# A change to a kernel

A Trainium2 kernel in raw Bass. Each change is traced through the code before it is run; then its result is given, and at the end why.

## The inputs

From the reference program:

~~~python
kernel_name = 'mk_conv_seq_d1_conv_nchw128_1b53e5'
~~~

The reference program's inputs, by name, type and shape:

~~~text
x: float32 [16, 128, 64, 64]
L0_conv_fc1_w: float32 [256, 128]
L0_conv_fc1_b: float32 [256]
L0_conv_dw_w: float32 [256, 1, 3, 3]
L0_conv_dw_b: float32 [256]
L0_conv_in_proj_w: float32 [512, 256]
L0_conv_in_proj_b: float32 [512]
L0_conv_x_proj_w: float32 [2, 48, 256]
L0_conv_dt_proj_w: float32 [2, 256, 16]
L0_conv_dt_proj_b: float32 [2, 256]
L0_conv_A_log: float32 [2, 256, 16]
L0_conv_Ds: float32 [2, 256]
L0_conv_out_norm_w: float32 [256]
L0_conv_out_norm_b: float32 [256]
L0_conv_out_proj_w: float32 [256, 256]
L0_conv_out_proj_b: float32 [256]
L0_conv_norm_w: float32 [256]
L0_conv_norm_b: float32 [256]
L0_conv_fc2_w: float32 [128, 256]
L0_conv_fc2_b: float32 [128]
~~~

## The kernel

This version passes the check below. Parts that the changes do not touch are left out, as marked.

~~~python
from contextlib import ExitStack
import numpy as np
import concourse.bass as bass
from concourse import mybir
ALU = mybir.AluOpType
ACT = mybir.ActivationFunctionType
F32 = mybir.dt.float32
BF16 = mybir.dt.bfloat16
IMAGES, DIM, H, W = 16, 128, 64, 64
P = 128
INNER, STATES, RANK, DIRS = 256, 16, 16, 2
HALVES = INNER // P
TOKENS = H * W
WIN = 512
WINS = TOKENS // WIN
BLOCKS = WIN // P
HALF = WIN // 2
PRES = TOKENS // HALF
ROWS = HALF // W
STEPS = DIRS * WINS
TAPS = 9
PARTS = 3
SPREAD = PARTS * STATES
C_AT, DT_AT = 64, 96
LOW = DT_AT + RANK
EPS = 1e-6
RING = 4
LAG = 3
CONV_SLOTS = range(7, 12)
CONV_CUTS = (0, 5, 10, 14, 17, 20)
C_PAIRS = 4
C_RING = 2 * C_PAIRS
LN_EXP_SET = "natural_log_exp_and_others"
SILU_SET = "silu_and_others"
class Step:
    def __init__(self, b, k, w, parity, first_image, last_image):
# ... lines 37 to 41 left out
        self.last = last_image and k == 1 and w0 == WINS - 1
        self.pre = not last_image
        self.pre_index = (b + 1) * PRES + k * WINS + w
# ... lines 45 to 57 left out
        if k == 1:
            self.post1 = w0 is None or w0 >= 1
            self.post2 = w0 is None or w0 >= 2
            self.p1 = b * WINS + w - 1
            self.p2 = b * WINS + w - 2
            self.p1_window, self.p2_window = w * -1 + WINS, w * -1 + (WINS + 1)
        else:
            self.post1 = w0 == 0 and not first_image
            self.post2 = w0 in (0, 1) and not first_image
            self.p1 = b * WINS - 1
            self.p1_window = 0
            self.p2 = b * WINS - 2 + w
            self.p2_window = 1 - w if w0 in (0, 1) else 0
def walk(engine, do_step):
    def image(b, first, last):
        for k in range(DIRS):
            head = WINS if first and k == 1 else 2
            for w in range(head):
                do_step(Step(b, k, w, w % 2, first, last))
            if head < WINS:
                with engine.Fori(1, WINS // 2 - 1) as j:
                    for par in range(2):
                        do_step(Step(b, k, 2 * j + par, par, first, last))
                for w in range(WINS - 2, WINS):
                    do_step(Step(b, k, w, w % 2, first, last))
    image(0, True, False)
    with engine.Fori(1, IMAGES - 1) as b:
        image(b, False, False)
    image(IMAGES - 1, False, True)
def blocks_of(window):
    if isinstance(window, int):
        return slice(window * BLOCKS, (window + 1) * BLOCKS)
    return bass.ds(window * BLOCKS, BLOCKS)
def wait(engine, sem, value):
    if isinstance(value, int) and value <= 0:
        return
    engine.wait_ge(sem, value)
def build(nc, d):
    ctx = ExitStack()
    with ctx:
        def sb(name, shape, dt=F32):
            return ctx.enter_context(nc.sbuf_tensor(name, shape, dt))
        def ps(name, shape):
            return ctx.enter_context(nc.psum_tensor(name, shape, F32))
        def sem(name):
            return ctx.enter_context(nc.semaphore(name))
        x_flat = d["x"].rearrange("b c h w -> b c (h w)")
        out_flat = d["out"].rearrange("b c h w -> b c (h w)")
        c_dram = nc.dram_tensor("c_scratch", (2, STATES, WIN), F32, kind="Internal").ap()
        xi_dram = nc.dram_tensor("xi_scratch", (IMAGES, P, HALVES, TOKENS), F32, kind="Internal").ap()
        z_dram = nc.dram_tensor("z_scratch", (IMAGES, P, HALVES, TOKENS), F32, kind="Internal").ap()
        ident = sb("ident", [P, P])
        select = sb("select", [SPREAD, STATES, P], BF16)
        minus = sb("minus", [SPREAD, 2, LOW], BF16)
        conv_w = sb("conv_w", [P, TAPS, INNER])
        edge_w = sb("edge_w", [TAPS + 1, INNER])
        in_w = sb("in_w", [P, HALVES, 2 * INNER])
        in_b = sb("in_b", [P, 2, HALVES])
# ... lines 116 to 119 left out
        A = sb("A", [P, DIRS, HALVES, STATES])
        D = sb("D", [P, DIRS, HALVES])
        D_sum = sb("D_sum", [P, HALVES])
        norm1_w = sb("norm1_w", [P, HALVES])
        norm1_b = sb("norm1_b", [P, HALVES])
        norm2_w = sb("norm2_w", [P, HALVES])
        norm2_b = sb("norm2_b", [P, HALVES])
        out_w = sb("out_w", [P, HALVES, INNER])
        out_b = sb("out_b", [1, INNER])
        fc2_w = sb("fc2_w", [P, HALVES, DIM])
        fc2_b = sb("fc2_b", [P, 1])
        minus_half = sb("minus_half", [P, BLOCKS])
        x_halo = sb("x_halo", [P, ROWS + 2, W + 2])
        edge_rows = sb("edge_rows", [TAPS + 1, HALF])
        hidden = sb("hidden", [P, HALVES, HALF])
        xi_out = sb("xi_out", [P, HALVES, HALF])
        z_out = sb("z_out", [P, HALVES, HALF])
        xi = [sb(f"xi{i}", [P, HALVES, WIN]) for i in range(2)]
        dt = [sb(f"dt{i}", [P, HALVES, WIN]) for i in range(2)]
        dtx = [sb(f"dtx{i}", [P, HALVES, WIN]) for i in range(2)]
        parts = [sb(f"parts{i}", [SPREAD, WIN], BF16) for i in range(2)]
        part_high = sb("part_high", [SPREAD, WIN], BF16)
        part_mid = sb("part_mid", [SPREAD, WIN], BF16)
# ... lines 143 to 152 left out
        yt = sb("yt", [P, BLOCKS, INNER])
        gated = sb("gated", [P, HALVES, WIN])
        z_in = sb("z_in", [P, HALVES, WIN])
        o = sb("o", [P, BLOCKS, INNER])
        o_t = sb("o_t", [P, HALVES, WIN])
# ... lines 158 to 165 left out
        minus_f32 = y0[0:SPREAD, STATES:STATES + 2, 0:LOW]
        dw_all = h[:, :, :, :].rearrange("p a b c -> p (a b c)")[:, 0:TAPS * INNER].rearrange("p (a b) -> p a b", a=TAPS)
        fc1_t = decay[:, 0, 0, 0:INNER]
        edge_scale = decay[0:TAPS + 1, 1, 0, 0:INNER]
        fc2_b_in = c_rows[:, 0, 0:1]
        b_bank = [ps(f"b_bank{i}", [P, WIN]) for i in range(2)]
        u_bank = [ps(f"u_bank{a}", [P, WIN]) for a in range(HALVES)]
        y_bank = ps("y_bank", [P, BLOCKS, INNER])
        post_bank = ps("post_bank", [P, WIN])
        pre_bank = ps("pre_bank", [P, WIN])
        z_banks = [post_bank, pre_bank]
        s_const = sem("constants_loaded")
        s_setup_dve = sem("setup_vector")
        s_setup_act = sem("setup_scalar")
        s_setup_pe = sem("setup_tensor")
        s_halo = sem("halo_loaded")
        s_xi_in = sem("xi_window_loaded")
        s_z_in = sem("z_window_loaded")
        s_x_in = sem("x_window_loaded")
        s_xi_st = sem("xi_stored")
        s_z_st = sem("z_stored")
        s_out_st = sem("output_stored")
        s_b = sem("b_broadcast")
        s_cst = sem("c_stored")
        s_c = [sem(f"c_pair{i}_loaded") for i in range(C_PAIRS)]
# ... lines 191 to 215 left out
        s_conv = sem("conv_ready")
# ... lines 217 to 228 left out
        s_g = sem("norm1_affine_done")
        s_gz = sem("gated_ready")
# ... lines 231 to 236 left out
        constants = [
            (ident[:, :], d["ident"]),
            (select_f32, d["select"].rearrange("r (j p) -> r j p", p=P)),
            (minus_f32, d["minus"].rearrange("r (i m) -> r i m", m=LOW)),
            (dw_all, d["dw_rep"].rearrange("p (t n) -> p t n", t=TAPS)),
            (fc1_t, d["fc1_t"]),
            (edge_w[:, :], d["edge_w"]),
            (edge_scale, d["edge_scale"]),
            (in_w[:, :, :], d["in_w_t"].rearrange("(a p) n -> p a n", p=P)),
# ... lines 246 to 248 left out
            (norm1_w[:, :], d["norm1_w"]),
            (norm1_b[:, :], d["norm1_b"]),
            (norm2_w[:, :], d["norm2_w"]),
            (norm2_b[:, :], d["norm2_b"]),
            (out_w[:, :, :], d["out_w_t"].rearrange("(a p) n -> p a n", p=P)),
            (out_b[:, :], d["out_b"]),
            (fc2_w[:, :, :], d["fc2_w_t"].rearrange("(a p) n -> p a n", p=P)),
            (fc2_b_in, d["fc2_b"]),
        ]
        SETUP_DVE = 9
        block = ctx.enter_context(nc.Block())
        @block.sync
        def _(sp):
            for where, what in constants:
                sp.dma_start(where, what).then_inc(s_const, 16)
            def ahead(*values):
                for v in values:
                    if isinstance(v, bass.AP):
                        sp.lower_ap_dma(v)
                    elif not isinstance(v, int):
                        sp.lower_val(v)
            def load_pre(q, b, hw):
                top, bottom = hw == 0, hw == PRES - 1
                inner = x_halo[:, :, 1:W + 1]
                if top:
                    pieces = [(0, 1, None), (1, ROWS + 2, 0)]
                elif bottom:
                    pieces = [(ROWS + 1, ROWS + 2, None), (0, ROWS + 1, hw * ROWS - 1)]
                else:
                    pieces = [(0, 2, hw * ROWS - 1), (2, ROWS + 2, hw * ROWS + 1)]
                src = [d["zero_row"].rearrange("p (r w) -> p r w", r=1) if row is None
                       else d["x"][b, :, row:row + hi - lo, :] for lo, hi, row in pieces]
                ahead(q, *src)
                wait(sp, s_conv, q)
                if isinstance(q, int) and q == 0:
                    sp.wait_ge(s_setup_dve, SETUP_DVE)
                for (lo, hi, _), rows in zip(pieces, src):
                    sp.dma_start(inner[:, lo:hi, :], rows).then_inc(s_halo, 16)
                sp.dma_start(edge_rows[:, :], d["edge_rows"][hw]).then_inc(s_halo, 16)
            def store_pre(q, b, hw):
                tok = slice(hw * HALF, (hw + 1) * HALF)
                xi_to, z_to = xi_dram[b, :, :, tok], z_dram[b, :, :, tok]
                ahead(q + 1, xi_to, z_to)
                wait(sp, s_xia, q + 1)
                sp.dma_start(xi_to, xi_out[:, :, :]).then_inc(s_xi_st, 16)
                wait(sp, s_za, q + 1)
                sp.dma_start(z_to, z_out[:, :, :]).then_inc(s_z_st, 16)
            def load_window(s1, b, k, win, par, skips=0):
                src = xi_dram[b, :, :, win * WIN:(win + 1) * WIN]
                stored = 16 * (b * PRES + 2 * win + 2)
                ahead(skips, stored, s1 - 1, 2 * s1, 2 * (s1 - 1), src)
                wait(sp, s_skip, skips)
                wait(sp, s_xi_st, stored)
                wait(sp, s_dtx, 2 * (s1 - 1))
                wait(sp, s_low, s1 - 1)
                wait(sp, s_lin, 2 * s1)
                sp.dma_start(xi[par][:, :, :], src).then_inc(s_xi_in, 16)
                sp.dma_start(low_w[:, :, :], d["low_w"][k].rearrange("(a p) n -> p a n", p=P)).then_inc(s_xi_in, 16)
                sp.dma_start(dt_w[DT_AT:LOW, :], d["dt_w_t"][k]).then_inc(s_xi_in, 16)
                sp.dma_start(dt_b[:, :], d["dt_b"][k]).then_inc(s_xi_in, 16)
            def load_z(p, b, win):
                src = z_dram[b, :, :, win * WIN:(win + 1) * WIN]
                stored = 16 * (b * PRES + 2 * win + 2)
                ahead(2 * p, stored, src)
                wait(sp, s_gz, 2 * p)
                wait(sp, s_z_st, stored)
                sp.dma_start(z_in[:, :, :], src).then_inc(s_z_in, 16)
            def load_x(p, b, win):
                src = x_flat[b, :, win * WIN:(win + 1) * WIN]
                ahead(p, src)
                wait(sp, s_res, p)
                sp.dma_start(x_in[:, :], src).then_inc(s_x_in, 16)
            def store_out(p, b, win):
                to = out_flat[b, :, win * WIN:(win + 1) * WIN]
                ahead(p + 1, to)
                wait(sp, s_res, p + 1)
                sp.dma_start(to, result[:, :]).then_inc(s_out_st, 16)
            load_pre(0, 0, 0)
            for hw in range(PRES):
                if hw + 1 < PRES:
                    load_pre(hw + 1, 0, hw + 1)
                store_pre(hw, 0, hw)
            load_window(0, 0, 0, 0, 0)
            def image(b, first, last):
                for i in range(STEPS):
                    k, w = divmod(i, WINS)
                    s = b * STEPS + i
                    q = (b + 1) * PRES + i
                    skips = b * WINS + max(0, i - WINS)
                    if i + 1 < STEPS:
                        k1, w1 = divmod(i + 1, WINS)
                        load_window(s + 1, b, k1, w1 if k1 == 0 else WINS - 1 - w1, (i + 1) % 2, skips)
                    elif not last:
                        load_window(s + 1, b + 1, 0, 0, 0, skips)
                    if k == 1 and w >= 1:
                        load_z(b * WINS + w - 1, b, WINS - w)
                    if k == 1 and w >= 2:
                        load_x(b * WINS + w - 2, b, WINS + 1 - w)
                    if not first and i == 0:
                        load_z(b * WINS - 1, b - 1, 0)
                    if not first and i < 2:
                        load_x(b * WINS - 2 + i, b - 1, 1 - i)
                    if not last:
                        load_pre(q, b + 1, i)
                    if i == 0:
                        if not first:
                            store_pre(q - 1, b, PRES - 1)
                    elif not last:
                        store_pre(q - 1, b + 1, i - 1)
                    if k == 1 and w >= 2:
                        store_out(b * WINS + w - 2, b, WINS + 1 - w)
                    if not first and i < 2:
                        store_out(b * WINS - 2 + i, b - 1, 1 - i)
            image(0, True, False)
            with sp.Fori(1, IMAGES - 1) as b:
                image(b, False, False)
            image(IMAGES - 1, False, True)
            end = IMAGES * WINS
            load_z(end - 1, IMAGES - 1, 0)
            for p in (end - 2, end - 1):
                load_x(p, IMAGES - 1, end - 1 - p)
                store_out(p, IMAGES - 1, end - 1 - p)
            sp.wait_ge(s_xi_st, 16 * IMAGES * PRES)
            sp.wait_ge(s_z_st, 16 * IMAGES * PRES)
            sp.wait_ge(s_out_st, 16 * end)
        @block.tensor
        def _(pe):
            mm = nc.tensor.matmul
            def turn(out, in_, start):
                return mm(out, in_, ident[:, :], is_transpose=True, start=start, stop=True, skip_group_check=True)
            pe.wait_ge(s_const, 16 * len(constants))
            for a in range(HALVES):
                last = mm(post_bank[:, 0:1], fc2_w[:, a, :], norm2_b[:, a:a + 1], start=(a == 0), stop=(a == HALVES - 1))
            last.then_inc(s_setup_pe, 1)
            def conv(q, lo, hi, bank=pre_bank):
                for i in range(lo, hi):
                    a, tap = divmod(i, TAPS + 1)
                    out = bank[:, a * HALF:(a + 1) * HALF]
                    if tap < TAPS:
                        dy, dx = divmod(tap, 3)
                        last = mm(out, conv_w[:, tap, a * P:(a + 1) * P], x_halo[:, dy:dy + ROWS, dx:dx + W],
                                  start=(tap == 0), stop=False)
                    else:
                        last = mm(out, edge_w[:, a * P:(a + 1) * P], edge_rows[:, :], start=False, stop=True)
                if hi == HALVES * (TAPS + 1):
                    last.then_inc(s_conv, 1)
            def in_proj(bank, base, a, done):
                out = bank[:, a * HALF:(a + 1) * HALF]
                cols = slice(base + a * P, base + (a + 1) * P)
                for c in range(HALVES):
                    last = mm(out, in_w[:, c, cols], hidden[:, c, :], start=(c == 0), stop=(c == HALVES - 1))
                if a == HALVES - 1:
                    last.then_inc(done, 1)
            def low_ranks(s1, par):
                pe.wait_ge(s_xi_in, 64 * (s1 + 1))
                for c in range(HALVES):
                    last = mm(pre_bank[0:LOW, :], low_w[:, c, :], xi[par][:, c, :], start=(c == 0), stop=(c == HALVES - 1))
                last.then_inc(s_low, 1)
            def subtract(s1, i):
                if i == 0:
                    pe.wait_ge(s_lowr, s1 + 1)
                    pe.wait_ge(s_high, s1 + 1)
                else:
                    pe.wait_ge(s_mid, s1 + 1)
                part = part_high if i == 0 else part_mid
                mm(pre_bank[0:LOW, :], minus[:, i, :], part[:, :], start=False, stop=True,
                   skip_group_check=True).then_inc(s_sub, 1)
            def dt_proj(s1, a):
                if a == 0:
                    pe.wait_ge(s_parts, s1 + 1)
                else:
                    pe.wait_ge(s_lin, 2 * s1 + 1)
                mm(pre_bank[:, :], dt_w[DT_AT:LOW, a * P:(a + 1) * P], low_rows[DT_AT:LOW, :],
                   start=True, stop=True).then_inc(s_dtp, 1)
            def spread_b(s, n, par):
                if n == 0:
                    pe.wait_ge(s_parts, s + 1)
                wait(pe, s_u0, s * STATES + n - 1)
                mm(b_bank[n % 2][:, :], select[:, n, :], parts[par][:, :], start=True, stop=True).then_inc(s_b, 1)
            def add_y(s, n, left, st):
                pe.wait_ge(s_hc, s * STATES + n + 1)
                if n == 0:
                    if left == 0:
                        pe.wait_ge(s_y0, st.kept_before + 1)
                    elif left == 1:
                        pe.wait_ge(s_yt, st.p1 + 1)
                for a in range(HALVES):
                    for j in range(BLOCKS):
                        last = turn(y_bank[:, j, a * P:(a + 1) * P], hc[:, n % RING, a, j * P:(j + 1) * P],
                                    start=(n == 0 and a == 0 and j % 2 == 0))
                last.then_inc(s_y, 1)
            def add_skip(count):
                pe.wait_ge(s_skip, count)
                for a in range(HALVES):
                    for j in range(BLOCKS):
                        last = turn(y_bank[:, j, a * P:(a + 1) * P], skip[:, a, j * P:(j + 1) * P], start=False)
                last.then_inc(s_skip_y, 1)
            def turn1(p, a):
                if a == 0:
                    pe.wait_ge(s_norm[0], p + 1)
                else:
                    pe.wait_ge(s_g, 2 * p + 1)
                for j in range(BLOCKS):
                    last = turn(post_bank[:, j * P:(j + 1) * P], yt[:, j, a * P:(a + 1) * P], start=True)
                last.then_inc(s_t1, 1)
            def out_proj(p, j):
                if j == 0:
                    pe.wait_ge(s_gz, 2 * p + 2)
                if j == 2:
                    pe.wait_ge(s_o, 2 * p + 1)
                out = post_bank[:, j % 2 * INNER:(j % 2 + 1) * INNER]
                for c in range(HALVES):
                    mm(out, gated[:, c, j * P:(j + 1) * P], out_w[:, c, :], start=(c == 0), stop=False)
                last = mm(out, ones[:, :], out_b[:, :], start=False, stop=True)
                if j % 2 == 1:
                    last.then_inc(s_op, 1)
            def turn2(p, a):
                if a == 0:
                    pe.wait_ge(s_norm[1], p + 1)
                else:
                    pe.wait_ge(s_ot, 2 * p + 1)
                for j in range(BLOCKS):
                    last = turn(post_bank[:, j * P:(j + 1) * P], o[:, j, a * P:(a + 1) * P], start=True)
                last.then_inc(s_t2, 1)
            def fc2(p):
                pe.wait_ge(s_ot, 2 * p + 2)
                for c in range(HALVES):
                    last = mm(post_bank[:, :], fc2_w[:, c, :], o_t[:, c, :], start=(c == 0), stop=(c == HALVES - 1))
                last.then_inc(s_fc2, 1)
            pe.wait_ge(s_setup_dve, SETUP_DVE)
            pe.wait_ge(s_setup_act, 3)
            def conv_alone(q, par):
                pe.wait_ge(s_halo, 48 * (q + 1))
                wait(pe, s_hid, q - 1)
                conv(q, 0, HALVES * (TAPS + 1), u_bank[par])
            def pre_alone(q, par):
                if not isinstance(q, int) or q + 1 < PRES:
                    conv_alone(q + 1, 1 - par)
                pe.wait_ge(s_hid, q + 1)
                wait(pe, s_xia, q - 1)
                wait(pe, s_za, q - 1)
                for a in range(HALVES):
                    in_proj(b_bank[par], 0, a, s_xip)
                for a in range(HALVES):
                    in_proj(z_banks[par], INNER, a, s_zp)
            conv_alone(0, 0)
            pre_alone(0, 0)
            pre_alone(1, 1)
            with pe.Fori(1, PRES // 2 - 1) as i:
                pre_alone(2 * i, 0)
                pre_alone(2 * i + 1, 1)
            pre_alone(PRES - 2, 0)
            pre_alone(PRES - 1, 1)
            pe.wait_ge(s_xia, PRES)
            pe.wait_ge(s_za, PRES)
            low_ranks(0, 0)
            subtract(0, 0)
# ... lines 506 to 509 left out
            def step(st):
                s, par, nxt = st.s, st.parity, 1 - st.parity
                for n in range(STATES):
# ... lines 513 to 516 left out
                    if not st.last:
                        if n == 1:
                            if st.finish:
                                pe.wait_ge(s_xia, st.pre_index)
                            low_ranks(s + 1, nxt)
                        if n in (2, 3):
                            subtract(s + 1, n - 2)
                        if n in (4, 5):
                            dt_proj(s + 1, n - 4)
                    if n == 3 and st.post2:
                        out_proj(st.p2, 1)
                    if n >= LAG:
                        add_y(s, n - LAG, st.left, st)
                    elif not st.first:
                        add_y(s - 1, STATES - LAG + n, None, st)
                    if n == 6 and st.k == 1:
                        add_skip(st.b * WINS + st.w + 1)
                    if st.pre:
                        if n == CONV_SLOTS[0]:
                            pe.wait_ge(s_halo, 48 * (st.pre_index + 1))
                            pe.wait_ge(s_lin, 2 * (s + 1) + 2)
                        if n in CONV_SLOTS:
                            i = n - CONV_SLOTS[0]
                            conv(st.pre_index, CONV_CUTS[i], CONV_CUTS[i + 1])
                        if n == 13:
                            pe.wait_ge(s_hid, st.pre_index + 1)
                        if n in (13, 14):
                            in_proj(pre_bank, 0, n - 13, s_xip)
                    if st.post2:
                        if n == 2:
                            if st.finish:
                                pe.wait_ge(s_za, st.pre_index)
                            out_proj(st.p2, 0)
                        if n in (4, 5):
                            out_proj(st.p2, n - 2)
                        if n == 10:
                            pe.wait_ge(s_o, 2 * st.p2 + 2)
                            turn2(st.p2, 0)
                        if n == 11:
                            turn2(st.p2, 1)
                        if n == 12:
                            fc2(st.p2)
                    if st.post1:
                        if n == 13:
                            if st.post2:
                                pe.wait_ge(s_res, st.p2 + 1)
                            elif st.finish:
                                pe.wait_ge(s_za, st.pre_index)
                            turn1(st.p1, 0)
                        if n == 14:
                            turn1(st.p1, 1)
                    if st.pre and n == 15:
                        if st.post1:
                            pe.wait_ge(s_g, 2 * st.p1 + 2)
                        elif st.post2:
                            pe.wait_ge(s_res, st.p2 + 1)
                        wait(pe, s_za, st.pre_index)
                        for a in range(HALVES):
                            in_proj(post_bank, INNER, a, s_zp)
# ... lines 576 to 592 left out
        def _(act):
# ... lines 594 to 598 left out
            nc.scalar.copy(minus[:, :, :], minus_f32).then_inc(s_setup_act, 1)
            def silu_in(to, bank, k, done):
                for a in range(HALVES):
                    last = run(to[:, a, :], bank[:, a * HALF:(a + 1) * HALF], ACT.Silu, bias=in_b[:, k, a:a + 1])
                last.then_inc(done, 1)
            def silu_hidden(q, bank=pre_bank):
                act.wait_ge(s_conv, q + 1)
                wait(act, s_zp, q)
                run(hidden[:, :, :], bank[:, :].rearrange("p (a n) -> p a n", a=HALVES), ACT.Silu).then_inc(s_hid, 1)
            def silu_xi_z(q, xi_bank=pre_bank, z_bank=post_bank):
                act.wait_ge(s_xip, q + 1)
                wait(act, s_xi_st, 16 * q)
                silu_in(xi_out, xi_bank, 0, s_xia)
                act.wait_ge(s_zp, q + 1)
                wait(act, s_z_st, 16 * q)
                silu_in(z_out, z_bank, 1, s_za)
            def split_high(s1, par):
                act.wait_ge(s_low, s1 + 1)
                wait(act, s_cst, 16 * s1)
                wait(act, s_dtp, 2 * s1)
                nc.scalar.copy(low_rows[C_AT:LOW, :], pre_bank[C_AT:LOW, :]).then_inc(s_lowr, 1)
                wait(act, s_sub, 2 * s1)
                nc.scalar.copy(part_high[:, :], pre_bank[0:SPREAD, :]).then_inc(s_high, 1)
                act.wait_ge(s_lowr, s1 + 1)
                for i in range(C_PAIRS):
                    wait(act, s_c[i], 32 * (s1 - 1))
                nc.scalar.dma_start(c_dram[par], low_rows[C_AT:C_AT + STATES, :]).then_inc(s_cst, 16)
            def split_mid(s1):
                act.wait_ge(s_sub, 2 * s1 + 1)
                nc.scalar.copy(part_mid[:, :], pre_bank[0:SPREAD, :]).then_inc(s_mid, 1)
            def split_low(s1, par):
                act.wait_ge(s_sub, 2 * s1 + 2)
                nc.scalar.copy(parts[par][:, :], pre_bank[0:SPREAD, :]).then_inc(s_parts, 1)
            def load_c(s1, par, m):
                act.wait_ge(s_cst, 16 * (s1 + 1))
                wait(act, s_hc, s1 * STATES + 2 * m + 2 - C_RING)
                at = 2 * (m % C_PAIRS)
                src = c_dram[par:par + 1, 2 * m:2 * m + 2, :].broadcast_to((P, 2, WIN))
                nc.scalar.dma_start(c_rows[:, at:at + 2, :], src).then_inc(s_c[m % C_PAIRS], 16)
            def dt_linear(s1, a):
                act.wait_ge(s_dtp, 2 * s1 + a + 1)
                if a == 0:
                    wait(act, s_dt, s1)
                run(dt_exp[:, a, :], pre_bank[:, :], ACT.Abs, bias=dt_b[:, a:a + 1]).then_inc(s_abs, 1)
                run(dt_lin[:, a, :], pre_bank[:, :], ACT.Relu, bias=dt_b[:, a:a + 1]).then_inc(s_lin, 1)
            def dt_softplus(s1):
                act.wait_ge(s_abs, 2 * s1 + 2)
                run(dt_exp[:, :, :], dt_exp[:, :, :], ACT.Exp, scale=-1.0).then_inc(s_e, 1)
                act.wait_ge(s_e, s1 + 1)
                run(dt_exp[:, :, :], dt_exp[:, :, :], ACT.Ln, bias=1.0).then_inc(s_ln, 1)
            def decays(st, n):
                s = st.s
                if n == 0:
                    act.wait_ge(s_dt, s + 1)
                wait(act, s_h, s * STATES + n - RING + 1)
                for a in range(HALVES):
                    last = run(decay[:, n % RING, a, :], dt[st.parity][:, a, :], ACT.Exp, scale=A[:, st.k, a, n:n + 1])
                last.then_inc(s_decay, 1)
            def affine1(p, a):
                act.wait_ge(s_t1, 2 * p + a + 1)
                run(gated[:, a, :], post_bank[:, :], ACT.Identity, bias=norm1_b[:, a:a + 1],
                    scale=norm1_w[:, a:a + 1]).then_inc(s_g, 1)
            def copy_o(p, a):
                act.wait_ge(s_op, 2 * p + a + 1)
                nc.scalar.copy(o[:, 2 * a:2 * a + 2, :], post_bank[:, :].rearrange("p (j n) -> p j n", j=2)).then_inc(s_o, 1)
            def copy_ot(p, a):
                act.wait_ge(s_t2, 2 * p + a + 1)
                if a == 0:
                    wait(act, s_fc2, p)
                nc.scalar.copy(o_t[:, a, :], post_bank[:, :]).then_inc(s_ot, 1)
            def normalize(i, buf, p):
                act.wait_ge(s_shift[i], p + 1)
                for j in range(BLOCKS):
                    last = run(buf[:, j, :], buf[:, j, :], ACT.Identity, bias=shift[i][:, j:j + 1], scale=rstd[i][:, j:j + 1])
                last.then_inc(s_norm[i], 1)
# ... lines 674 to 683 left out
            nc.scalar.preload_act_table_set(LN_EXP_SET)
            act.wait_ge(s_setup_dve, SETUP_DVE)
            split_high(0, 0)
            split_mid(0)
# ... lines 688 to 692 left out
            def step(st):
# ... lines 694 to 696 left out
                for n in range(STATES):
# ... lines 698 to 734 left out
                    if st.post2:
# ... lines 736 to 739 left out
                        if n == 11:
                            copy_ot(st.p2, 1)
                    if st.post1 and n == 8:
                        normalize(0, yt, st.p1)
                    if st.pre and n == 12:
                        nc.scalar.preload_act_table_set(SILU_SET)
                        silu_hidden(st.pre_index)
                        nc.scalar.preload_act_table_set(LN_EXP_SET)
                    if st.post1 and n in (13, 14):
                        affine1(st.p1, n - 13)
            walk(act, step)
            end = IMAGES * WINS
# ... lines 752 to 756 left out
                copy_o(p, 0)
                copy_o(p, 1)
                normalize(1, o, p)
                copy_ot(p, 0)
                copy_ot(p, 1)
        @block.vector
        def _(dve):
            V = nc.vector
            dve.wait_ge(s_const, 16 * len(constants))
            V.memset(x_halo[:, :, :], 0.0).then_inc(s_setup_dve, 1)
            V.memset(ones[:, :], 1.0).then_inc(s_setup_dve, 1)
            V.memset(minus_half[:, :], -0.5).then_inc(s_setup_dve, 1)
            V.tensor_tensor(conv_w[:, :, :], dw_all, fc1_t.rearrange("p (t n) -> p t n", t=1).broadcast_to((P, TAPS, INNER)),
                            ALU.mult).then_inc(s_setup_dve, 1)
            V.tensor_tensor(edge_w[:, :], edge_w[:, :], edge_scale, ALU.mult).then_inc(s_setup_dve, 1)
            V.tensor_tensor(D_sum[:, :], D[:, 0, :], D[:, 1, :], ALU.add).then_inc(s_setup_dve, 1)
            dve.wait_ge(s_setup_act, 1)
            V.tensor_scalar(A[:, :, :, :], A[:, :, :, :], -1.0, None, ALU.mult).then_inc(s_setup_dve, 1)
            dve.wait_ge(s_setup_pe, 1)
            V.tensor_tensor(fc2_b[:, :], post_bank[:, 0:1], fc2_b_in, ALU.add).then_inc(s_setup_dve, 1)
            V.tensor_tensor(fc2_w[:, :, :], fc2_w[:, :, :],
                            norm2_w[:, :].rearrange("p (a n) -> p a n", n=1).broadcast_to((P, HALVES, DIM)),
                            ALU.mult).then_inc(s_setup_dve, 1)
            dve.wait_ge(s_setup_dve, SETUP_DVE)
            def dt_sum(s1, par):
                dve.wait_ge(s_ln, s1 + 1)
                dve.wait_ge(s_lin, 2 * s1 + 2)
                V.tensor_tensor(dt[par][:, :, :], dt_exp[:, :, :], dt_lin[:, :, :], ALU.add).then_inc(s_dt, 1)
            def norm_stats(i, src, p):
                for j in range(BLOCKS):
                    V.bn_stats(stats[i][:, j, :], src[:, j, :]).then_inc(s_stat[i], 1)
            def norm_moments(i, p):
                dve.wait_ge(s_stat[i], BLOCKS * (p + 1))
                V.memset(var_eps[i][:, :], EPS).then_inc(s_ve[i], 1)
                for j in range(BLOCKS):
                    V.bn_aggr(moments[i][:, j, :], stats[i][:, j, :]).then_inc(s_mom[i], 1)
            def norm_var(i, p):
                dve.wait_ge(s_ve[i], 2 * p + 1)
                dve.wait_ge(s_mom[i], BLOCKS * (p + 1))
                V.tensor_tensor(var_eps[i][:, :], var_eps[i][:, :], moments[i][:, :, 1], ALU.add).then_inc(s_ve[i], 1)
            def norm_shift(i, p):
                dve.wait_ge(s_rstd[i], p + 1)
                wait(dve, s_norm[i], p)
                V.scalar_tensor_tensor(out=shift[i][:, :], in0=moments[i][:, :, 0], scalar=-1.0, in1=rstd[i][:, :],
                                       op0=ALU.mult, op1=ALU.mult).then_inc(s_shift[i], 1)
            def total_y(s, p, window):
                dve.wait_ge(s_y, s * STATES)
                dve.wait_ge(s_skip_y, p + 1)
                wait(dve, s_t1, 2 * p)
                dve.wait_ge(s_y0, p + 1)
                V.tensor_tensor(yt[:, :, :], y_bank[:, :, :], y0[:, blocks_of(window), :],
                                ALU.add).then_inc(s_yt, 1)
            def finish_out(p):
                dve.wait_ge(s_fc2, p + 1)
                dve.wait_ge(s_x_in, 16 * (p + 1))
                wait(dve, s_out_st, 16 * p)
                V.scalar_tensor_tensor(out=result[:, :], in0=post_bank[:, :], scalar=fc2_b[:, 0:1], in1=x_in[:, :],
                                       op0=ALU.add, op1=ALU.add).then_inc(s_res, 1)
            dt_sum(0, 0)
            def step(st):
# ... lines 817 to 819 left out
                def make_u(n, a, done):
                    V.tensor_tensor(u_bank[a][:, :], dtx[par][:, a, :], b_bank[n % 2][:, :], ALU.mult).then_inc(done, 1)
                def scan(n, a, done):
                    V.tensor_tensor_scan(h[:, n % RING, a, way], decay[:, n % RING, a, way], u_bank[a][:, way],
                                         0.0 if st.static_w == 0 else carry[:, n, a:a + 1],
                                         ALU.mult, ALU.add).then_inc(done, 1)
                def keep_carry(n, step_of):
                    dve.wait_ge(s_h, step_of * STATES + n + 1)
                    V.tensor_copy(carry[:, n - RING + 1:n + 1, :], h[:, :, :, end]).then_inc(s_carry, 1)
                kept = s * (STATES // RING - 1) + (st.b * DIRS + k) * (WINS - 1) + st.w
                for n in range(STATES):
# ... lines 831 to 861 left out
                    if st.post1:
                        if n == 2:
                            total_y(s, st.p1, st.p1_window)
                        if n == 4:
                            dve.wait_ge(s_yt, st.p1 + 1)
                            norm_stats(0, yt, st.p1)
                        if n == 5:
                            norm_var(0, st.p1)
                    if st.post2:
                        if n == 6:
                            dve.wait_ge(s_o, 2 * st.p2 + 2)
                            norm_stats(1, o, st.p2)
                        if n == 7:
                            norm_var(1, st.p2)
                        if n == 12:
                            finish_out(st.p2)
            walk(dve, step)
            end = IMAGES * WINS
# ... lines 880 to 889 left out
                norm_var(1, p)
                norm_shift(1, p)
                finish_out(p)
        @block.gpsimd
        def _(pool):
            G = nc.gpsimd
            def inverse_root(i, p):
                pool.wait_ge(s_ve[i], 2 * p + 2)
                G.tensor_tensor(rstd[i][:, :], var_eps[i][:, :], minus_half[:, :], ALU.pow).then_inc(s_rstd[i], 1)
            def gate(p, a):
                pool.wait_ge(s_g, 2 * p + 1 + a)
                pool.wait_ge(s_z_in, 16 * (p + 1))
                G.tensor_tensor(gated[:, a, :], gated[:, a, :], z_in[:, a, :], ALU.mult).then_inc(s_gz, 1)
            def dt_times_x(s1, par, a):
                if a == 0:
                    pool.wait_ge(s_xi_in, 64 * (s1 + 1))
                    pool.wait_ge(s_dt, s1 + 1)
                G.tensor_tensor(dtx[par][:, a, :], dt[par][:, a, :], xi[par][:, a, :], ALU.mult).then_inc(s_dtx, 1)
            pool.wait_ge(s_setup_dve, SETUP_DVE)
            for a in range(HALVES):
                dt_times_x(0, 0, a)
            def step(st):
                for n in range(STATES):
                    count = st.s * STATES + n
                    pool.wait_ge(s_h, count + 1)
                    if n % 2 == 0:
                        pool.wait_ge(s_c[n // 2 % C_PAIRS], 16 * (2 * st.s + n // C_RING + 1))
                    wait(pool, s_y, count - RING + 1)
                    G.tensor_tensor(hc[:, n % RING, :, :], h[:, n % RING, :, :],
                                    c_rows[:, n % C_RING, :].rearrange("p (a n) -> p a n", a=1).broadcast_to((P, HALVES, WIN)),
                                    ALU.mult).then_inc(s_hc, 1)
                    if st.post1 and n == 5:
                        inverse_root(0, st.p1)
                    if st.post2 and n == 7:
                        inverse_root(1, st.p2)
                    if not st.last and n in (10, 11):
                        dt_times_x(st.s + 1, 1 - st.parity, n - 10)
                    if st.post1 and n in (14, 15):
                        gate(st.p1, n - 14)
            walk(pool, step)
            end = IMAGES * WINS
            inverse_root(0, end - 1)
            for p in (end - 2, end - 1):
                if p == end - 1:
                    gate(p, 0)
                    gate(p, 1)
                inverse_root(1, p)
def edge_table():
    inside = np.ones((PRES, TAPS + 1, ROWS, W), np.float32)
    for tap in range(TAPS):
        dy, dx = divmod(tap, 3)
        if dy == 0:
            inside[0, tap, 0, :] = 0
        if dy == 2:
            inside[PRES - 1, tap, ROWS - 1, :] = 0
        if dx == 0:
            inside[:, tap, :, 0] = 0
        if dx == 2:
            inside[:, tap, :, W - 1] = 0
    return inside.reshape(PRES, TAPS + 1, HALF)
def select_table():
    table = np.zeros((SPREAD, STATES, P), np.float32)
    for r in range(SPREAD):
        table[r, r % STATES, :] = 1
    return table.reshape(SPREAD, STATES * P)
def minus_table():
    table = np.zeros((SPREAD, 2, LOW), np.float32)
    for i in range(2):
        for r in range((i + 1) * STATES, SPREAD):
            table[r, i, r] = -1
    return table.reshape(SPREAD, 2 * LOW)
def kernel(**inputs):
    import concourse.bacc as bacc
# ... lines 963 to 965 left out
    B, C = xw[:, RANK:RANK + STATES, :], xw[:, RANK + STATES:, :]
# ... lines 967 to 997 left out
    for name, a in arrays.items():
        a = np.ascontiguousarray(a)
        feed[f"in_{name}"] = a
        d[name] = nc.dram_tensor(f"in_{name}", a.shape, mybir.dt.from_np(a.dtype), kind="ExternalInput").ap()
    d["out"] = nc.dram_tensor("out_0", (IMAGES, DIM, H, W), F32, kind="ExternalOutput").ap()
# ... lines 1003 to 1006 left out
~~~

## The check

Each version is built for the chip and then run in the instruction-level simulator with its race detector on. The run must end, and the outputs must be finite and agree with the reference within bounds. A version can fail by a data race, a semaphore race, a deadlock, NaN or inf, wrong values, a read of memory that it has not written, or a refusal by the build. The simulator fills memory that was never written with NaN and refuses most reads of bytes that still belong to an earlier tile. The race detector takes semaphore waits and drains, with what follows from them, as order. Queue order serves between TensorE's matmuls and transposes, except in the row-tile case below; on another engine it does not order a compute instruction's write after an earlier compute instruction's read, whatever the distance. It also counts as data races, when nothing orders them, two engines on one PSUM bank and 32-partition quadrant, reads included; two matmuls from different row tiles of one tiling mode into one bank and quadrant; and two Pool instructions in which different Q7 cores both read or both write the same 16 partitions, the cores being counted from each operand's start partition. A wait on an engine's compute instruction covers its earlier compute instructions. Most reads of SBUF or PSUM bytes last written under another tensor's name are refused, padding included.

## Change 1, to the kernel above

~~~diff
--- before.py
+++ after.py
@@ -129,8 +129,8 @@
         fc2_w = sb("fc2_w", [P, HALVES, DIM])
         fc2_b = sb("fc2_b", [P, 1])
         minus_half = sb("minus_half", [P, BLOCKS])
-        x_halo = sb("x_halo", [P, ROWS + 2, W + 2])
-        edge_rows = sb("edge_rows", [TAPS + 1, HALF])
+        x_halo = [sb(f"x_halo{i}", [P, ROWS + 2, W + 2]) for i in range(2)]
+        edge_rows = [sb(f"edge_rows{i}", [TAPS + 1, HALF]) for i in range(2)]
         hidden = sb("hidden", [P, HALVES, HALF])
         xi_out = sb("xi_out", [P, HALVES, HALF])
         z_out = sb("z_out", [P, HALVES, HALF])
@@ -255,7 +255,7 @@
             (fc2_w[:, :, :], d["fc2_w_t"].rearrange("(a p) n -> p a n", p=P)),
             (fc2_b_in, d["fc2_b"]),
         ]
-        SETUP_DVE = 9
+        SETUP_DVE = 10
         block = ctx.enter_context(nc.Block())
         @block.sync
         def _(sp):
@@ -267,9 +267,9 @@
                         sp.lower_ap_dma(v)
                     elif not isinstance(v, int):
                         sp.lower_val(v)
-            def load_pre(q, b, hw):
+            def load_pre(q, b, hw, par):
                 top, bottom = hw == 0, hw == PRES - 1
-                inner = x_halo[:, :, 1:W + 1]
+                inner = x_halo[par][:, :, 1:W + 1]
                 if top:
                     pieces = [(0, 1, None), (1, ROWS + 2, 0)]
                 elif bottom:
@@ -278,13 +278,13 @@
                     pieces = [(0, 2, hw * ROWS - 1), (2, ROWS + 2, hw * ROWS + 1)]
                 src = [d["zero_row"].rearrange("p (r w) -> p r w", r=1) if row is None
                        else d["x"][b, :, row:row + hi - lo, :] for lo, hi, row in pieces]
-                ahead(q, *src)
-                wait(sp, s_conv, q)
+                ahead(q - 1, *src)
+                wait(sp, s_conv, q - 1)
                 if isinstance(q, int) and q == 0:
                     sp.wait_ge(s_setup_dve, SETUP_DVE)
                 for (lo, hi, _), rows in zip(pieces, src):
                     sp.dma_start(inner[:, lo:hi, :], rows).then_inc(s_halo, 16)
-                sp.dma_start(edge_rows[:, :], d["edge_rows"][hw]).then_inc(s_halo, 16)
+                sp.dma_start(edge_rows[par][:, :], d["edge_rows"][hw]).then_inc(s_halo, 16)
             def store_pre(q, b, hw):
                 tok = slice(hw * HALF, (hw + 1) * HALF)
                 xi_to, z_to = xi_dram[b, :, :, tok], z_dram[b, :, :, tok]
@@ -323,10 +323,11 @@
                 ahead(p + 1, to)
                 wait(sp, s_res, p + 1)
                 sp.dma_start(to, result[:, :]).then_inc(s_out_st, 16)
-            load_pre(0, 0, 0)
+            load_pre(0, 0, 0, 0)
+            load_pre(1, 0, 1, 1)
             for hw in range(PRES):
-                if hw + 1 < PRES:
-                    load_pre(hw + 1, 0, hw + 1)
+                if hw + 2 < PRES:
+                    load_pre(hw + 2, 0, hw + 2, hw % 2)
                 store_pre(hw, 0, hw)
             load_window(0, 0, 0, 0, 0)
             def image(b, first, last):
@@ -349,7 +350,7 @@
                     if not first and i < 2:
                         load_x(b * WINS - 2 + i, b - 1, 1 - i)
                     if not last:
-                        load_pre(q, b + 1, i)
+                        load_pre(q, b + 1, i, i % 2)
                     if i == 0:
                         if not first:
                             store_pre(q - 1, b, PRES - 1)
@@ -380,16 +381,16 @@
             for a in range(HALVES):
                 last = mm(post_bank[:, 0:1], fc2_w[:, a, :], norm2_b[:, a:a + 1], start=(a == 0), stop=(a == HALVES - 1))
             last.then_inc(s_setup_pe, 1)
-            def conv(q, lo, hi, bank=pre_bank):
+            def conv(q, par, lo, hi, bank=pre_bank):
                 for i in range(lo, hi):
                     a, tap = divmod(i, TAPS + 1)
                     out = bank[:, a * HALF:(a + 1) * HALF]
                     if tap < TAPS:
                         dy, dx = divmod(tap, 3)
-                        last = mm(out, conv_w[:, tap, a * P:(a + 1) * P], x_halo[:, dy:dy + ROWS, dx:dx + W],
+                        last = mm(out, conv_w[:, tap, a * P:(a + 1) * P], x_halo[par][:, dy:dy + ROWS, dx:dx + W],
                                   start=(tap == 0), stop=False)
                     else:
-                        last = mm(out, edge_w[:, a * P:(a + 1) * P], edge_rows[:, :], start=False, stop=True)
+                        last = mm(out, edge_w[:, a * P:(a + 1) * P], edge_rows[par][:, :], start=False, stop=True)
                 if hi == HALVES * (TAPS + 1):
                     last.then_inc(s_conv, 1)
             def in_proj(bank, base, a, done):
@@ -452,8 +453,8 @@
                     last = turn(post_bank[:, j * P:(j + 1) * P], yt[:, j, a * P:(a + 1) * P], start=True)
                 last.then_inc(s_t1, 1)
             def out_proj(p, j):
-                if j == 0:
-                    pe.wait_ge(s_gz, 2 * p + 2)
+                if j % 2 == 0:
+                    pe.wait_ge(s_gz, 2 * p + j // 2 + 1)
                 if j == 2:
                     pe.wait_ge(s_o, 2 * p + 1)
                 out = post_bank[:, j % 2 * INNER:(j % 2 + 1) * INNER]
@@ -480,7 +481,7 @@
             def conv_alone(q, par):
                 pe.wait_ge(s_halo, 48 * (q + 1))
                 wait(pe, s_hid, q - 1)
-                conv(q, 0, HALVES * (TAPS + 1), u_bank[par])
+                conv(q, par, 0, HALVES * (TAPS + 1), u_bank[par])
             def pre_alone(q, par):
                 if not isinstance(q, int) or q + 1 < PRES:
                     conv_alone(q + 1, 1 - par)
@@ -537,7 +538,7 @@
                             pe.wait_ge(s_lin, 2 * (s + 1) + 2)
                         if n in CONV_SLOTS:
                             i = n - CONV_SLOTS[0]
-                            conv(st.pre_index, CONV_CUTS[i], CONV_CUTS[i + 1])
+                            conv(st.pre_index, par, CONV_CUTS[i], CONV_CUTS[i + 1])
                         if n == 13:
                             pe.wait_ge(s_hid, st.pre_index + 1)
                         if n in (13, 14):
@@ -763,7 +764,8 @@
         def _(dve):
             V = nc.vector
             dve.wait_ge(s_const, 16 * len(constants))
-            V.memset(x_halo[:, :, :], 0.0).then_inc(s_setup_dve, 1)
+            for x_rows in x_halo:
+                V.memset(x_rows[:, :, :], 0.0).then_inc(s_setup_dve, 1)
             V.memset(ones[:, :], 1.0).then_inc(s_setup_dve, 1)
             V.memset(minus_half[:, :], -0.5).then_inc(s_setup_dve, 1)
             V.tensor_tensor(conv_w[:, :, :], dw_all, fc1_t.rearrange("p (t n) -> p t n", t=1).broadcast_to((P, TAPS, INNER)),
@@ -896,10 +898,12 @@
             def inverse_root(i, p):
                 pool.wait_ge(s_ve[i], 2 * p + 2)
                 G.tensor_tensor(rstd[i][:, :], var_eps[i][:, :], minus_half[:, :], ALU.pow).then_inc(s_rstd[i], 1)
-            def gate(p, a):
-                pool.wait_ge(s_g, 2 * p + 1 + a)
-                pool.wait_ge(s_z_in, 16 * (p + 1))
-                G.tensor_tensor(gated[:, a, :], gated[:, a, :], z_in[:, a, :], ALU.mult).then_inc(s_gz, 1)
+            def gate(p, part):
+                if part == 0:
+                    pool.wait_ge(s_g, 2 * p + 2)
+                    pool.wait_ge(s_z_in, 16 * (p + 1))
+                tok = slice(part * HALF, (part + 1) * HALF)
+                G.tensor_tensor(gated[:, :, tok], gated[:, :, tok], z_in[:, :, tok], ALU.mult).then_inc(s_gz, 1)
             def dt_times_x(s1, par, a):
                 if a == 0:
                     pool.wait_ge(s_xi_in, 64 * (s1 + 1))
@@ -924,15 +928,17 @@
                         inverse_root(1, st.p2)
                     if not st.last and n in (10, 11):
                         dt_times_x(st.s + 1, 1 - st.parity, n - 10)
-                    if st.post1 and n in (14, 15):
-                        gate(st.p1, n - 14)
+                    if st.post2 and n == 1:
+                        gate(st.p2, 1)
+                    if st.post1 and n == 14:
+                        gate(st.p1, 0)
             walk(pool, step)
             end = IMAGES * WINS
             inverse_root(0, end - 1)
             for p in (end - 2, end - 1):
                 if p == end - 1:
                     gate(p, 0)
-                    gate(p, 1)
+                gate(p, 1)
                 inverse_root(1, p)
 def edge_table():
     inside = np.ones((PRES, TAPS + 1, ROWS, W), np.float32)
~~~

### Trace

1. The diff in order:
- `x_halo` and `edge_rows` become lists of two SBUF tensors.
- `SETUP_DVE` goes from 9 to 10.
- `load_pre` takes `par`, writes buffer `par`, and waits `s_conv` at `q - 1` instead of `q`. `s_halo` stays a single semaphore.
- The SP prologue issues loads 0 and 1, then load `hw + 2` inside the loop. In `image` the load gets `i % 2`.
- `conv` and its two callers take `par`.
- `out_proj` waits `s_gz` at `2p + j//2 + 1` for j = 0 and j = 2.
- The DVE setup clears both halos.
- `gate` splits by token half instead of channel half. Part 1 moves to n = 1 of the next step, and the Pool tail changes.

2. Buffers and space. Per partition the halo adds 6*66*4 = 1584 bytes and the edge rows add 256*4 = 1024, together 2608 bytes. The full SBUF total cannot be formed, since tensor declarations are left out, and the growth is small. Both operands keep their shapes and dtypes for matmul and DMA.

3. `SETUP_DVE`. The DVE increments are two halo memsets, ones, minus_half, conv_w, edge_w, D_sum, A, fc2_b and fc2_w. That is ten, which agrees with the constant. The padding columns of `x_halo1` are therefore cleared under that name. Load 1 carries no setup wait of its own, but it follows load 0 on SP, where `if isinstance(q, int) and q == 0:` waits for all ten.

4. Does each conv read the buffer its load filled? Load q in `image` has q = (b+1)*16 + i, so its parity is i % 2. The conv in a step uses `st.parity` = w % 2, with `pre_index` = (b+1)*PRES + k*8 + w, which has the same parity. In the prologue, load 2 (hw = 0) goes to buffer 0 and load 15 (hw = 13) to buffer 1. `conv_alone(0, 0)` and `conv_alone(q + 1, 1 - par)` agree with that.

5. Can load q overwrite a buffer still being read? Load q reuses the buffer of conv q-2. `wait(sp, s_conv, q - 1)` is met only when conv q-2 has completed, because conv number c raises the count to c+1. For q = 2 the wait is 1, conv 0. For q = 16 the wait is 15, conv 14. The write-after-read is closed.

6. Does the read-after-write still hold through the shared `s_halo`? PE waits `pe.wait_ge(s_halo, 48 * (q + 1))`, and each load posts three increments of 16.
- Before the change, load q+1 waited for `s_conv` >= q+1, that is for conv q. Conv q itself had waited for 48*(q+1), so load q had fully landed before load q+1 was issued. Only one load was in flight.
- After the change, load q+1 waits only for `s_conv` >= q, conv q-1. Conv q-1 covers loads up to q-1. Nothing makes load q+1 wait for load q.

7. First trip with numbers. SP issues load 0 (zero row, rows 0..8, edge table 0), then load 1 (`wait(sp, s_conv, 0)` returns at once because the value is not positive), with pieces of 2 and 4 rows and edge table 1. Six DMAs stand in flight on `s_halo`, 96 in all. PE's `conv_alone(0, 0)` waits for 48. Any three DMAs' worth of increments meets it, for example both small pieces of load 0 plus load 1's edge table, or partial engine increments of all six. The Trainium skill's DMA page states that completion is not FIFO per issuing engine, and that two DMAs in flight sharing one semaphore let a wait pass before the earlier one has landed. SP's queue order therefore does not close this.

8. A middle trip. In step i of a middle image, load q is issued after `s_conv` >= q-1. The preceding SP work includes `store_pre(q - 2, ...)` from the previous step, which waits `s_za` >= q-1 and so only reaches conv q-2. Load q-1 went out in the previous step and no SP wait in between covers it. PE's wait for conv q-1, 48*q, can take increments from load q. Other waits, such as `load_window`'s on `s_lin`, do not depend on load q-1. The overlap thus persists beyond the prologue.

9. Do other counters in the kernel tolerate two loads in flight? For `s_xi_in`, `load_window` waits `s_lin` >= 2*s1, which follows low_ranks(s1-1) and its wait for 64*s1, so the previous load has landed. For `s_z_in`, `load_z` waits `s_gz` >= 2p, after the gate that waited for z. `s_c` has one semaphore per pair. So `s_halo` alone now holds two loads at once.

10. Gate halves. Part 0 covers tokens 0..255 of both channel halves and waits `s_g` >= 2p+2 and z. `out_proj` j = 0, 1 reads tokens 0..255 after `s_gz` >= 2p+1. j = 2, 3 reads the rest after 2p+2. Part 1 runs on Pool after part 0, so its z and affine waits are already passed. The step after `p1` has `p2` equal to that p: w = 3 has p1 = 2, w = 4 has p2 = 2. At the image turn, k = 0, w = 0 gives p1 = 8b-1, and w = 1 gives p2 = 8b-1.

11. Does the moved gate deadlock? Pool at n = 14 waits affine1(p,1), which needs turn1 on PE at n = 14. There add_y(s, 11) needs hc 11, already issued by Pool. At n = 1 of the next step part 1 needs nothing later, and PE first needs it at n = 4. `load_z(p)` waits `s_gz` >= 2p, reached at n = 1, and the next window load stands ahead of it in SP's queue. The next affine1 writes `gated` after turn1, which PE issues after `out_proj`, so both gate parts have finished. In the tail, gate(end-2, 1) precedes inverse_root(1, end-2), then both parts of end-1 follow. Some ACT lines there are left out, but the printed counts balance.

12. Weighing. The parity, reuse waits, setup count and gate counts all close. The failing place is `s_halo`: on every schedule loads 0 and 1 are both outstanding on one counter without order, and the wait for 48 can be met by differing increments. That is met first, at the earliest conv. The consequence, conv reading rows not yet landed, is the same fault seen as a data race, but its direct form is the ambiguous wait. The forecast is a semaphore race.

Verdict before the run: it fails with a semaphore race (chance of passing: 5 in 100).

### Result

The version failed with a semaphore race.

~~~text
SemaphoreRace: PE (I-1475) waits for semaphore $104 halo_loaded >= 48, which can be met by SP (I-72) (incremented it to 16), SP (I-73) (incremented it to 32), SP (I-74) (incremented it to 48) and also by SP (I-75) (incremented it to 64), SP (I-76) (incremented it to 80), SP (I-77) (incremented it to 96): on hardware the wait may pass after either.
~~~

## Trying a fix

Step 7 found this fault: PE (I-1475) is `conv_alone(0, 0)` waiting for 48 on $104; SP (I-72) to (I-74) are load 0, reaching 48, and (I-75) to (I-77) are load 1, reaching 97 minus 1, or 96. Each halo buffer needs its own counter.

~~~diff
--- before.py
+++ after.py
@@ -179,5 +179,5 @@
         s_setup_act = sem("setup_scalar")
         s_setup_pe = sem("setup_tensor")
-        s_halo = sem("halo_loaded")
+        s_halo = [sem(f"halo{i}_loaded") for i in range(2)]
         s_xi_in = sem("xi_window_loaded")
         s_z_in = sem("z_window_loaded")
@@ -284,6 +284,6 @@
                     sp.wait_ge(s_setup_dve, SETUP_DVE)
                 for (lo, hi, _), rows in zip(pieces, src):
-                    sp.dma_start(inner[:, lo:hi, :], rows).then_inc(s_halo, 16)
-                sp.dma_start(edge_rows[par][:, :], d["edge_rows"][hw]).then_inc(s_halo, 16)
+                    sp.dma_start(inner[:, lo:hi, :], rows).then_inc(s_halo[par], 16)
+                sp.dma_start(edge_rows[par][:, :], d["edge_rows"][hw]).then_inc(s_halo[par], 16)
             def store_pre(q, b, hw):
                 tok = slice(hw * HALF, (hw + 1) * HALF)
@@ -480,5 +480,5 @@
             pe.wait_ge(s_setup_act, 3)
             def conv_alone(q, par):
-                pe.wait_ge(s_halo, 48 * (q + 1))
+                pe.wait_ge(s_halo[par], 24 * (q - par) + 48)
                 wait(pe, s_hid, q - 1)
                 conv(q, par, 0, HALVES * (TAPS + 1), u_bank[par])
@@ -535,5 +535,5 @@
                     if st.pre:
                         if n == CONV_SLOTS[0]:
-                            pe.wait_ge(s_halo, 48 * (st.pre_index + 1))
+                            pe.wait_ge(s_halo[par], 24 * (st.pre_index - par) + 48)
                             pe.wait_ge(s_lin, 2 * (s + 1) + 2)
                         if n in CONV_SLOTS:
~~~

Load q is number (q - par) / 2 on its counter, so its conv waits for 24 * (q - par) + 48: 48, 48, 96, 96 for q = 0 to 3. Load q + 2 waits for conv q, which waited for load q, so increments on one counter stay ordered. One semaphore is added. A left-out use of `s_halo` or a second fault in the moved gates is the remaining risk; the printed gate counts balance, so passing is likely. Chance of passing: 88 in 100.

The patched version passed the check.

The run confirms that one counter per halo buffer cures the fault; the patched version was not run on a chip. The patch adds no order between the two loads and keeps both in flight, and it gives up no part of the change. The moved gates and the Pool tail passed only together with this patch. The printed code shows no other place to mend.

## Why change 1 failed

The rule, from the Trainium skill's DMA page, is one semaphore per in-flight slot: the issuing queue does not order completions, so a later load's increments can fill the count awaited for an earlier one. Stale data was observed on trn2 when two in-flight DMAs shared a semaphore, so on a chip the conv could read stale halo or edge rows too.

Before the change `wait(sp, s_conv, q)` protected these lines: it held each load until a conv that had itself waited for the previous load. This version on a chip: not run.

The trace in hindsight. Steps 6 and 7 decided it. Step 7 is wrong in "rows 0..8": the piece `(1, ROWS + 2, 0)` with ROWS = 4 loads five rows, 0 to 4. Step 8 is too broad in "no SP wait in between covers it": at i = 10 to 15, `load_z` precedes `load_pre` and waits for `gate(p2, 1)`. That follows `gate(p, 0)` of the same window, hence `turn1`, which PE issued after conv q-1. At i = 0 and 1 `load_x`'s `s_res` wait covers it as well, and at i = 2 the `s_res` wait of `store_out` at the end of step 1 does, since `finish_out` there follows `fc2`, which PE issued after conv q-1. The overlap remains possible at steps such as i = 3. The last sentence of step 6, "Nothing makes load q+1 wait for load q", is too broad in the same way. The first result settles only the prologue pair; the gate and tail are supported by the pass of the patched version, which keeps them.

To carry over. When a change, such as a second buffer, lets a DMA be issued before the previous one has been waited for, check whether both still increment one semaphore, and whether the wait can be met by the later one's increments.
